# A change to a kernel

A Trainium2 kernel in raw Bass. Each change is traced through the code before it is run; then its result is given, and at the end why.

## The inputs

The reference program's inputs, by name, type and shape:

~~~text
x: float32 [12500, 32]
src: int32 [400000]
dst: int32 [400000]
edge_attr_10: float32 [400000, 10]
edge_attr_3: float32 [400000, 3]
edge_attr_32: float32 [400000, 32]
edge_weight: float32 [400000]
L1_gnn_u: float32 [1, 4]
L1_gnn_m1_g1: float32 [64]
L1_gnn_m1_b1: float32 [64]
L1_gnn_m1_w1: float32 [64, 64]
L1_gnn_m1_c1: float32 [64]
L1_gnn_m1_g2: float32 [64]
L1_gnn_m1_b2: float32 [64]
L1_gnn_m1_w2: float32 [64, 64]
L1_gnn_m1_c2: float32 [64]
L1_gnn_m1_g3: float32 [64]
L1_gnn_m1_b3: float32 [64]
L1_gnn_m1_w3: float32 [64, 64]
L1_gnn_m1_c3: float32 [64]
L1_gnn_m2_g1: float32 [96]
L1_gnn_m2_b1: float32 [96]
L1_gnn_m2_w1: float32 [96, 96]
L1_gnn_m2_c1: float32 [96]
L1_gnn_m2_g2: float32 [96]
L1_gnn_m2_b2: float32 [96]
L1_gnn_m2_w2: float32 [96, 96]
L1_gnn_m2_c2: float32 [96]
L1_gnn_m2_g3: float32 [96]
L1_gnn_m2_b3: float32 [96]
L1_gnn_m2_w3: float32 [96, 32]
L1_gnn_m2_c3: float32 [32]
L2_gnn_w: float32 [4, 32, 32]
L2_gnn_fc_w: float32 [1, 64]
L2_gnn_fc_b: float32 [1]
L2_gnn_bias: float32 [32]
L3_gnn_fc1_w1: float32 [10, 16]
L3_gnn_fc1_w2: float32 [16, 512]
L3_gnn_fc2_w1: float32 [10, 16]
L3_gnn_fc2_w2: float32 [16, 384]
~~~

## The kernel

This version passes the check below. Parts that the changes do not touch are left out, as marked.

~~~python
from contextlib import ExitStack
import numpy as np
import concourse.bass as bass
from concourse import mybir
P = 128
T = 5
SLOTS = 5
N, E, F = 12500, 400000, 32
NB = -(-N // P)
NP = NB * P
GROUPS = E // (P * T)
ITERS = GROUPS // SLOTS
# ... lines 13 to 21 left out
AX = mybir.AxisListType
EPS = 1e-5
SPAN = 16
STRIPS = 3
VT = 294
VR = VT * P
SCAN = VT // STRIPS
LONG = STRIPS * P
assert VR >= NP + E // SPAN and SCAN * STRIPS == VT and SCAN <= P
ONE, FULL = 1, 16
# ... lines 32 to 46 left out
def cut(ap, **sizes):
    return ap.rearrange("p (t w) -> p t w", **sizes)
# ... lines 49 to 66 left out
HALF_WINDOWS = 2 * NB
HALF_P = P // 2
WIDE = F + 1
SPLIT = 100
QUARTERS, QE = 4, T * P // 4
def first_hot(nc, m, g, j):
    return nc.vector.tensor_tensor(cut(m["onehot"][j][:, :], t=T), rep(m["keys"][:, bass.ds(T * g, T)], 2, P),
                                   rep(m["ps"][RAMP_BANK][:, 0:P], 1, T), ALU.is_equal)
def further_hot(nc, m, g, k):
    return nc.vector.scalar_tensor_tensor(cut(m["onehot_more"][:, :], t=T), rep(m["keys"][:, bass.ds(T * g, T)], 2, P),
                                          m["starts"][:, bass.ds(k, 1)], rep(m["ps"][RAMP_BANK][:, 0:P], 1, T),
                                          ALU.subtract, ALU.is_equal)
def half_window_of(nc, eng, m, s, g):
    eng.sem_inc(s["windows"], 1)
    word = eng.value_load(m["window"][0:1, bass.ds(g, 1)], min_val=0, max_val=2 ** 31 - 1)
    first = nc.s_assert_within(word & 255, 0, HALF_WINDOWS - 1, skip_runtime_bounds_check_because="a half window's number")
    n = nc.s_assert_within((word >> 8) & 127, 1, NB, skip_runtime_bounds_check_because="a group has one visit or more")
    further = nc.s_assert_within(word >> 15, 0, GROUPS * NB, skip_runtime_bounds_check_because="at most NB visits each")
    return first, n, further
def sums_done(nc, dve, m, s, last="added"):
    _, n, further = half_window_of(nc, dve, m, s, GROUPS - 1)
    before = further + GROUPS - 1
    dve.wait_ge(s[last], ONE + before + n)
def split_visits_dve(nc, dve, m, s, g, acc, width):
    first, n, further = half_window_of(nc, dve, m, s, g)
    before = further + g
    def add(k, at):
        dve.wait_ge(s["summed"], ONE + before + k + 1)
        dve.wait_ge(s["gained"], ONE + before + k)
        nc.vector.tensor_reduce(m["joined"][:, :], m["ps"][7][:, 0:PIECES * width].rearrange("p (k w) -> p w k", k=PIECES), AX.X, ALU.add
                                ).then_inc(s["added"], 1)
        dve.wait_ge(s["added"], ONE + before + k + 1)
        block = acc[:, bass.ds(at * width, width)]
        nc.vector.tensor_tensor(block, block, m["joined"][:, :], ALU.add).then_inc(s["gained"], 1)
# ... lines 101 to 104 left out
def visits_pe(nc, pe, m, s, g, j, rows, width):
    _, n, further = half_window_of(nc, pe, m, s, g)
    before = further + g
# ... lines 108 to 110 left out
            mm = nc.tensor.matmul(m["ps"][7][:, 0:width], hot[:, t * P:(t + 1) * P], rows[:, t, :],
                                  start=t == 0, stop=t == T - 1)
# ... lines 113 to 117 left out
def halves_sp(sp, m, s, width):
    odd, to = m["acc"], m["acc_moved"]
# ... lines 120 to 139 left out
def key_row_of(m, g, rows="key_rows"):
# ... lines 141 to 171 left out
                link(nc.vector.tensor_copy(before, m["ps"][5][0:GC, c:c + 1]))
# ... lines 173 to 194 left out
                nc.tensor.transpose(m["ps"][c][0:GC, 0:P], m["least"][:, cols], m["ident"][:, :])
                mm = nc.tensor.transpose(m["ps"][c][0:GC, P:2 * P], m["most"][:, cols], m["ident"][:, :])
            mm.then_inc(s["turned"], 1)
            pe.wait_ge(s["counted"], ONE + 1)
            nc.tensor.matmul(m["ps"][5][0:GC, 0:SLOTS], m["before"][0:GC, 0:GC], m["wide"][0:GC, :], start=True, stop=True)
            nc.tensor.matmul(m["ps"][6][0:GC, 0:SLOTS], m["ones"][0:GC, 0:GC], m["wide"][0:GC, :],
                             start=True, stop=True).then_inc(s["prefixed"], 1)
# ... lines 202 to 217 left out
                mm = nc.tensor.transpose(m["ps"][k][0:width, (i % 4) * P:(i % 4 + 1) * P], m["keys"][:, i * P:i * P + width],
                                         m["ident"][:, :])
        mm.then_inc(s["turned"], 1)
def turn_keys_act(nc, act, m, s, cols):
    whole_tiles, banks = full_rows(cols)
    for k in range(banks):
        act.wait_ge(s["turned"], ONE + k + 1)
        whole = min(4 * P, max(whole_tiles - 4 * k, 0) * P)
        to = m["rows_turned"][:, 4 * P * k:4 * P * (k + 1)]
# ... lines 227 to 307 left out
            nc.vector.tensor_scalar(m["before"][:, :], m["ramp"][:, :], m["part"][:, :], None, ALU.is_gt)
# ... lines 309 to 333 left out
                nc.tensor.matmul(m["ps"][k][:, 0:T * F], m["zeros"][:, :], m["zero_row"][:, 0:T * F], start=True, stop=False,
                                 skip_group_check=True)
            nc.tensor.matmul(m["ps"][3][:, 0:T * NB], m["zeros"][:, :], m["zero_row"][:, 0:T * NB], start=True, stop=False,
                             skip_group_check=True)
# ... lines 338 to 340 left out
                    pe.sem_inc(s["going"], 1)
                    for t in range(T):
                        mm = nc.tensor.matmul(m["ps"][3][:, t * NB:(t + 1) * NB], m["hot_low"][j][:, t * P:(t + 1) * P],
                                              m["hot_high"][j][:, t * NB:(t + 1) * NB],
                                              start=False, stop=False, skip_group_check=True)
                    mm.then_inc(s["counted"][j], 1)
                    pe.wait_ge(s["squared"], ONE + SLOTS * i + j + 1)
                    nc.tensor.matmul(m["ps"][1][:, 0:T * F], m["ones"][:, :], m["attr"][j][:, :],
                                     start=False, stop=False, skip_group_check=True)
                    nc.tensor.matmul(m["ps"][2][:, 0:T * F], m["ones"][:, :], m["attr_square"][j][:, :],
                                     start=False, stop=False, skip_group_check=True).then_inc(s["attr_used"][j], 1)
            nc.tensor.matmul(m["ps"][3][:, 0:T * NB], m["zeros"][:, :], m["zero_row"][:, 0:T * NB], start=False, stop=True,
                             skip_group_check=True).then_inc(s["histogram"], 1)
# ... lines 354 to 359 left out
        self.nc, self.m, self.s, self.per, self.first = nc, m, s, RANKED[stage], RANKED_FROM[stage]
        self.look, self.ramp = m["ps"][look_bank][:, 0:T * NB], ramp
    def at(self, i, n):
        return self.per * i + n
# ... lines 364 to 389 left out
        pe.sem_inc(s["going"], 1)
        for t in range(T):
            mm = nc.tensor.matmul(m["ps"][2 + t // 4][:, t % 4 * P:(t % 4 + 1) * P], m["hot_low"][n][:, t * P:(t + 1) * P],
                                  m["ident_half"][:, :], start=True, stop=True)
# ... lines 394 to 408 left out
        pe.sem_inc(s["going"], 1)
# ... lines 410 to 415 left out
            mm = nc.tensor.matmul(m["ps"][COUNT_BANK][:, wide], m["hot_low"][n][:, tile], m["hot_high"][n][:, wide],
                                  start=False, stop=False, skip_group_check=True)
# ... lines 418 to 430 left out
def stage_convolve(nc, m, s):
    W = F + 1
# ... lines 433 to 437 left out
        pe.sem_inc(s["going"], 1)
        for q in range(QUARTERS):
            rows = slice(32 * q, 32 * q + EMB)
            mm = nc.tensor.matmul(m["ps"][0][32 * q:32 * q + 2 * K16, 0:QE], m["w_hidden"][rows, :], m["emb"][j][rows, :], start=True, stop=True)
# ... lines 442 to 449 left out
    with nc.Block() as block:
        @block.vector
        def _(dve):
# ... lines 453 to 461 left out
            split = m["x_split"][:, :].rearrange("p (b w) -> p b w", w=SPLIT)
# ... lines 463 to 465 left out
            for k in range(PIECES):
                piece = split[:, :, WIDE * k:WIDE * k + F]
# ... lines 468 to 472 left out
            link(nc.vector.tensor_copy(m["ps"][RAMP_BANK][:, 0:P], m["ramp"][:, :]))
# ... lines 474 to 493 left out
            acc = m["acc"][:, 0:NB * W].rearrange("p (b w) -> p b w", w=W)
# ... lines 495 to 517 left out
            nc.tensor.matmul(m["ps"][COUNT_BANK][:, 0:T * NB], m["ident"][:, :], m["base"][:, :], start=True, stop=False,
                             skip_group_check=True)
# ... lines 520 to 551 left out
                sp.sem_inc(s["going_sp"], 1)
# ... lines 553 to 572 left out
        def _(pool):
            pool.wait_ge(s["stored"], 16)
            with pool.Fori(0, ITERS) as i:
                for j in range(SLOTS):
                    pool.wait_ge(s["indexed"][j], 16 * (i + 1))
                    pool.wait_ge(s["used"][j], ONE + i)
                    pool.sem_inc(s["going"], 1)
                    for t in range(T):
                        nc.gpsimd.indirect_dma_start(
                            out=m["rows"][j][:, t * SPLIT:(t + 1) * SPLIT], out_offset=None, in_=m["split_table"],
                            in_offset=bass.IndirectOffsetOnAxis(ap=m["index"][j][:, t:t + 1], axis=0),
# ... lines 584 to 586 left out
CHUNK = 500
# ... lines 588 to 601 left out
def stage_bases(nc, m, s):
# ... lines 603 to 605 left out
    with nc.Block() as block:
        @block.vector
        def _(dve):
# ... lines 609 to 618 left out
            link(nc.vector.tensor_copy(total, m["ps"][1][:, 0:NB]))
            link(nc.vector.tensor_copy(near, total))
            d = 1
            to, at = far, near
            while d < NB:
                link(nc.vector.tensor_copy(to[:, 0:d], at[:, 0:d]))
                link(nc.vector.tensor_tensor(to[:, d:NB], at[:, d:NB], at[:, 0:NB - d], ALU.add))
                to, at = at, to
                d *= 2
            link(nc.vector.tensor_tensor(at, at, total, ALU.subtract))
            link(nc.vector.tensor_tensor(at, at, m["ps"][0][:, 0:NB], ALU.add))
# ... lines 630 to 636 left out
            nc.tensor.matmul(m["ps"][0][:, 0:NB], m["before"][:, :], m["spans"][:, :], start=True, stop=True)
            nc.tensor.matmul(m["ps"][1][:, 0:NB], m["ones"][:, :], m["spans"][:, :], start=True, stop=True).then_inc(s["prefixed"], 1)
def stage_edges_first(nc, m, s):
# ... lines 640 to 643 left out
    with nc.Block() as block:
# ... lines 645 to 666 left out
        def _(pool):
            pool.wait_ge(s["stored"], 16)
            with pool.Fori(0, ITERS) as i:
                for j in range(SLOTS):
                    pool.wait_ge(s["indexed"][j], 16 * (i + 1))
                    pool.wait_ge(s["turned"][j], ONE + i)
                    pool.sem_inc(s["going"], 1)
                    for t in range(T):
                        nc.gpsimd.indirect_dma_start(
                            out=m["rows"][j][:, t * C2:t * C2 + F], out_offset=None, in_=m["x_table"],
                            in_offset=bass.IndirectOffsetOnAxis(ap=m["index"][j][:, t:t + 1], axis=0),
# ... lines 678 to 689 left out
                nc.vector.tensor_copy(row[:, 0:F], m["ps"][0][0:1, k * F:(k + 1) * F])
# ... lines 691 to 704 left out
                nc.vector.tensor_copy(m["flipped"][k][:, 0:512], m["ps"][0][0:C2, :])
                nc.vector.tensor_copy(m["flipped"][k][:, 512:], m["ps"][1][0:C2, 0:P]).then_inc(s["flipped"], 1)
# ... lines 707 to 742 left out
        def _(pe):
# ... lines 744 to 753 left out
            def turn(i, j):
# ... lines 755 to 758 left out
                for t in range(T):
                    to = m["ps"][t // 4][0:C2, (t % 4) * P:(t % 4 + 1) * P]
                    mm = nc.tensor.transpose(to, m["rows"][j][:, t * C2:(t + 1) * C2], m["ident"][:, :])
                mm.then_inc(s["turned"][j], 1)
            def multiply(i, j):
# ... lines 764 to 767 left out
                flipped = m["flipped"][j % 2]
# ... lines 769 to 777 left out
XA = F + HEADS
# ... lines 779 to 800 left out
def stage_edges_second(nc, m, s):
    W = H + 1
    bank = lambda j: m["ps"][PRODUCT_BANKS[j]][:, 0:T * H]
    pieces = lambda j: m["pieces"][j][:, :].rearrange("p (t k w) -> p t k w", t=T, k=PIECES)
    piece = lambda j, k: pieces(j)[:, :, k, 0:H]
# ... lines 806 to 974 left out
def stage_nodes(nc, m, s):
    W = H + 1
    SW = SLAB * P
    with nc.Block() as block:
# ... lines 979 to 1087 left out
        def _(pe):
# ... lines 1089 to 1108 left out
            for layer in range(3):
# ... lines 1110 to 1118 left out
                with pe.Fori(0, NCHUNKS) as c:
# ... lines 1120 to 1122 left out
                    to = m["ps"][0][0:wide, 0:CHUNK]
# ... lines 1124 to 1136 left out
PIECES = 3
def stage_attention_tables(nc, m, s):
    with nc.Block() as block:
# ... lines 1140 to 1201 left out
        def _(dve):
# ... lines 1203 to 1246 left out
            turned = m["ps"][4][:, 0:STRIPS * SCAN].rearrange("p (c q) -> p q c", q=SCAN)
# ... lines 1248 to 1254 left out
            rest = m["left"][:, :].rearrange("p (b c) -> p b c", c=XA)
            pieces = m["row_pieces"][:, :].rearrange("p (b k c) -> p b k c", k=PIECES, c=XA)
# ... lines 1257 to 1260 left out
def stage_attention_scatter(nc, m, s):
    OWN = PIECES * XA
    OF_BANK = ((0, 3), (3, T))
    banks = lambda j, k: m["ps"][2 * (j % 3) + k]
    owned = lambda j, t: banks(j, t // 3)[:, (t % 3) * OWN:(t % 3 + 1) * OWN]
    of_window = lambda w: m["row_pieces"][:, bass.ds(w * OWN, OWN)]
    def turned_further_dve(dve, i, j):
        _, n, further = half_window_of(nc, dve, m, s, SLOTS * i + j)
# ... lines 1269 to 1285 left out
    def own_pe(pe, i, j):
        g = SLOTS * i + j
        first, n, further = half_window_of(nc, pe, m, s, g)
# ... lines 1289 to 1358 left out
def stage_attention_weigh(nc, m, s):
# ... lines 1360 to 1366 left out
    def weigh(eng, j, first, last):
        v, first, last = first // SPAN, first % SPAN, (last - 1) % SPAN + 1
# ... lines 1369 to 1401 left out
    with nc.Block() as block:
# ... lines 1403 to 1411 left out
        def _(pool):
            def owns(i, j):
# ... lines 1414 to 1416 left out
                for v in range(VG):
                    nc.gpsimd.indirect_dma_start(
                        out=m["own"][j][:, v * HEADS:(v + 1) * HEADS], out_offset=None, in_=m["own_dram"],
                        in_offset=bass.IndirectOffsetOnAxis(ap=m["source_now"][j][:, v:v + 1], axis=0),
# ... lines 1421 to 1553 left out
def stage_attention_unite(nc, m, s):
    W = HF + HEADS
# ... lines 1556 to 1592 left out
    with nc.Block() as block:
# ... lines 1594 to 1610 left out
        def _(dve):
# ... lines 1612 to 1623 left out
            acc = m["acc"][:, 0:NB * W].rearrange("p (b w) -> p b w", w=W)
# ... lines 1625 to 1676 left out
U8, K16 = 8, 16
# ... lines 1678 to 1681 left out
ST = 5 * U8
TP_BEHIND, TP_AHEAD = 3, 2
def turn_words_dve(nc, link, m):
    window, words, first, visits = m["window"][0:1, :], m["turn_words"][0:1, :], m["row_first"][0:1, :], m["row_visits"][0:1, :]
# ... lines 1686 to 1696 left out
def stage_directions(nc, m, s):
    with nc.Block() as block:
        @block.sync
        def _(sp):
# ... lines 1701 to 1704 left out
            for c in range(3):
                to = slice((c + 1) * P, (c + 2) * P)
# ... lines 1707 to 1710 left out
            for dotted in range(2):
                for u in range(U8):
                    rows = m["w_second"][K16 * u:K16 * (u + 1), 4 * U8 * dotted:4 * U8 * (dotted + 1)]
                    for k in range(2):
                        part = m["conv_w2"][:, (1 - k) * P:(2 - k) * P].rearrange("k (o e n) -> k o e n", e=2, n=U8)[:, :, dotted, u]
                        sp.dma_start(rows[:, k * U8:(k + 1) * U8], part, allow_slow_non_contiguous=True).then_inc(s["weights"], 16)
                    part = m["conv_w2"][:, 256 + 64 * dotted:320 + 64 * dotted].rearrange("k (o n) -> k o n", n=U8)[:, :, u]
                    sp.dma_start(rows[:, 2 * U8:3 * U8], part, allow_slow_non_contiguous=True).then_inc(s["weights"], 16)
            sp.wait_ge(s["permuted"], ONE + 2)
            sp.dma_start(m["squared"][0:HALF_P, NB * F:HALF_WINDOWS * F], m["tmp"][HALF_P:P, :]).then_inc(s["halves_in"], 16)
            sp.dma_start(m["squared"][HALF_P:P, NB * F:(HALF_WINDOWS - 1) * F], m["tmp"][0:HALF_P, F:NB * F]).then_inc(s["halves_in"], 16)
            sp.dma_start(m["x_table"].rearrange("(b p) f -> p b f", p=P), m["tmp"][:, :].rearrange("p (b f) -> p b f", f=F)).then_inc(s["stored"], 16)
            sp.wait_ge(s["aimed"], ONE + 1)
            sp.dma_start(m["dirs_dram"], m["dirs"][:, :]).then_inc(s["stored"], 16)
            sp.wait_ge(s["stored"], 32)
        @block.vector
        def _(dve):
# ... lines 1728 to 1730 left out
            nc.vector.memset(m["squared"][HALF_P:P, (HALF_WINDOWS - 1) * F:HALF_WINDOWS * F], 0.0).then_inc(s["cleared"], 1)
            x = m["x"][:, :].rearrange("p (b f) -> p b f", f=F)
            to = m["tmp"][:, :].rearrange("p (b f) -> p b f", f=F)
            nc.vector.tensor_copy(to[:, :, 0:24].rearrange("p b (c w) -> p b c w", c=3),
                                  x[:, :, U8:F].rearrange("p b (w c) -> p b c w", c=3)).then_inc(s["permuted"], 1)
            nc.vector.tensor_copy(to[:, :, 24:F], x[:, :, 0:U8]).then_inc(s["permuted"], 1)
# ... lines 1737 to 1741 left out
            dve.wait_ge(s["halves_in"], 32)
            for k in range(PIECES):
                piece = m["x_pieces"][:, :].rearrange("p (b e k w) -> p b e k w", e=4, k=PIECES, w=U8)[:, :, :, k, :]
                piece, rest = (v.rearrange("p b e w -> p (b e) w") for v in (piece, left))
# ... lines 1746 to 1754 left out
            dve.wait_ge(s["weights"], 16 * (8 + 6 * U8))
# ... lines 1756 to 1764 left out
            link(nc.vector.tensor_scalar(m["unit_sum"][:, 0:U8], m["ramp"][:, 0:U8], m["unit"][:, P:P + 1], None, ALU.is_equal))
# ... lines 1766 to 1773 left out
HALVES = ((0, 3 * P), (3 * P, 2 * P))
def stage_tensor_product(nc, m, s):
    W = F
    CHUNKS = 4
    blocks = lambda: m["u"][:, :].rearrange("p (t b w) -> p t b w", t=T, b=4)
    axes = lambda j: m["axes"][j][:, :].rearrange("p (t c) -> p t c", c=3)
    columns = lambda half: slice(HALVES[half][0], sum(HALVES[half]))
    bank_pair = lambda at, width: m["banks"][:, at * 512:(at + 2) * 512].rearrange("p (k e) -> p k e", k=2)[:, :, 0:width]
# ... lines 1782 to 1788 stand in the diff
        return [ROUNDS * r + 1 + k for k in range(ROUNDS)]
    def at(i, j, off):
        return i + (j + off) // SLOTS, (j + off) % SLOTS
    def there(i, j, off):
        return not isinstance(i, int) or 0 <= SLOTS * i + j + off < GROUPS
    def hot(g, k):
        return nc.vector.scalar_tensor_tensor(cut(m["onehot_more"][:, :], t=T), rep(m["keys"][:, bass.ds(T * g, T)], 2, P),
                                              m["starts"][:, bass.ds(k, 1)], rep(m["ramp"][:, :], 1, T), ALU.subtract, ALU.is_equal)
    def words_of(eng, g):
        eng.sem_inc(s["windows"], 1)
        word = eng.value_load(m["window"][32:33, bass.ds(g, 1)], min_val=0, max_val=2 ** 30)
        block = lambda v: nc.s_assert_within(v, 0, HALF_WINDOWS - 1, skip_runtime_bounds_check_because="a half window's number")
        visits = lambda v: nc.s_assert_within(v, 0, NB, skip_runtime_bounds_check_because="a group's visits")
        return block(word & 255), visits((word >> 15) & 127), block(word >> 22), visits((word >> 8) & 127)
    def turn_words(eng, i, j):
        g = SLOTS * i + j
        if isinstance(i, int) and not 0 <= g < GROUPS:
# ... lines 1806 to 1816 stand in the diff
        if again:
            sp.wait_ge(s["gated"], ONE + g - SLOTS + 1)
        sp.dma_start(m["key_row"][j % 3][:, :], key_row_of(m, g, "dst_rows")).then_inc(s["key_in"][j], 16)
        sp.dma_start(m["axes"][j][:, :], m["dirs_dram"][:, bass.ds(g * 3 * T, 3 * T)]).then_inc(s["axes_in"][j], 16)
        sp.dma_start(m["strength"][j][:, :], m["edge_weight"][:, bass.ds(g * T, T)]).then_inc(s["axes_in"][j], 16)
        if again:
            sp.wait_ge(s["doubled"], ONE + CHUNKS * (g - SLOTS + 1))
        for k, name in enumerate(("h1", "h2")):
# ... lines 1825 to 1845 stand in the diff
    def act_outputs(act, i, j, half):
        act.wait_ge(s["contracted"], ONE + 2 * (SLOTS * i + j) + half + 1)
        nc.scalar.copy(m["outputs"][:, columns(half)], m["ps"][1][:, 0:HALVES[half][1]]).then_inc(s["outputs_out"], 1)
# ... lines 1849 to 1851 left out
    def act_units(act, i, j, half):
        act.wait_ge(s["unit_sums"], ONE + 2 * (SLOTS * i + j) + half + 1)
        nc.scalar.copy(m["units"][half][:, :], m["ps"][1][:, 0:HALVES[half][1]]).then_inc(s["units_out"], 1)
    def act_turn(act, i, j):
# ... lines 1856 to 1861 left out
        if there(i, j, -1):
            act_outputs(act, *at(i, j, -1), 1)
        if there(i, j, -2):
# ... lines 1865 to 1874 stand in the diff
        g = SLOTS * i + j
        u, r = blocks(), axes(j)
        part = m["dots"][:, :].rearrange("p (t c w) -> p t c w", t=T, c=3)
        dve.wait_ge(s["copied"][j], ONE + i + 1)
        dve.wait_ge(s["owned"], ONE + g + 1)
        nc.vector.tensor_reduce(m["u"][:, :].rearrange("p (b w) -> p b w", w=F)[:, :, K16 + U8:F],
                                m["ps"][0][:, 0:T * OWN].rearrange("p (b k w) -> p b w k", k=PIECES, w=U8), AX.X, ALU.add).then_inc(s["joined"], 1)
        dve.wait_ge(s["joined"], ONE + g + 1)
        dve.wait_ge(s["axes_in"][j], 32 * (i + 1))
        nc.vector.tensor_tensor(part, u[:, :, 0:3, K16:2 * K16], rep(r, 3, K16), ALU.mult).then_inc(s["multiplied"], 1)
        nc.vector.tensor_tensor(u[:, :, 0:3, 0:K16], rep(u[:, :, 3, K16:2 * K16], 2, 3), rep(r, 3, K16), ALU.mult)
        dve.wait_ge(s["multiplied"], ONE + g + 1)
        nc.vector.tensor_reduce(u[:, :, 3, 0:K16], part.rearrange("p t c w -> p t w c"), AX.X, ALU.add).then_inc(s["prepared"], 1)
    def dve_first(dve, i, j, half):
# ... lines 1889 to 1891 left out
        for pair in range(2):
            dve.wait_ge(s["brackets"], ONE + CHUNKS * (SLOTS * i + j) + 2 * half + pair + 1)
            nc.vector.tensor_tensor(m["first"][2 * half + pair][:, :].rearrange("p (k e) -> p k e", k=2), bank_pair(4 + 2 * pair, width),
                                    rep(m["h1"][j][:, columns(half)], 1, 2), ALU.mult).then_inc(s["weighted"], 1)
# ... lines 1896 to 1902 left out
    def dve_totals(dve, i, j):
# ... lines 1904 to 1907 left out
        summed = cut(m["summed"][:, :], t=T)
        dve.wait_ge(s["returned"], ONE + g + 1)
        dve.wait_ge(s["prepared"], ONE + (min(g + 4, GROUPS) if isinstance(i, int) else g + 4))
        nc.vector.tensor_tensor(along, out[:, :, 1:4, 0:K16], rep(r, 3, K16), ALU.mult).then_inc(s["along"], 1)
        nc.vector.tensor_tensor(vectors, rep(out[:, :, 0, K16:K16 + U8], 2, 3), rep(r, 3, U8), ALU.mult).then_inc(s["vector_parts"], 1)
        dve.wait_ge(s["along"], ONE + g + 1)
        nc.vector.tensor_reduce(summed, along.rearrange("p t c w -> p t w c"), AX.X, ALU.add).then_inc(s["totalled"], 1)
        dve.wait_ge(s["vector_parts"], ONE + g + 1)
        nc.vector.tensor_tensor(vectors, vectors, out[:, :, 1:4, K16:K16 + U8], ALU.add).then_inc(s["vectored"], 1)
        dve.wait_ge(s["totalled"], ONE + g + 1)
        nc.vector.tensor_tensor(cut(m["unbounded"][:, :], t=T), summed, out[:, :, 0, 0:K16], ALU.add).then_inc(s["summed_up"], 1)
# ... lines 1919 to 1924 left out
    def dve_rows(dve, i, j):
        g = SLOTS * i + j
        rows = cut(m["rows"][j][:, :], t=T)
        dve.wait_ge(s["vectored"], ONE + g + 1)
        dve.wait_ge(s["gated"], ONE + g + 1)
        nc.vector.tensor_tensor(rows[:, :, K16:ST].rearrange("p t (w c) -> p t c w", c=3),
                                m["vectors"][:, :].rearrange("p (t c w) -> p t c w", t=T, c=3),
                                rep(rows[:, :, 0:U8], 2, 3), ALU.mult).then_inc(s["edge_rows"], 1)
    def dve_turned_further(dve, i, j, n):
        def turned(k):
            return nc.vector.tensor_scalar(m["turned_more"][:, :], m["key_row"][j % 3][:, :], m["part_at"][:, k], None, ALU.is_equal)
        with dve.If(n > 1):
            _, visits, further = half_window_of(nc, dve, m, s, SLOTS * i + j)
            dve.wait_ge(s["key_in"][j], 16 * (i + 1))
            turned(slice(1, 2)).then_inc(s["more_turned"], 1)
            with dve.If(visits > 2), dve.Fori(2, visits) as k:
                dve.wait_ge(s["more_owned"], ONE + further + k - 1)
                turned(bass.ds(k, 1)).then_inc(s["more_turned"], 1)
            dve.wait_ge(s["more_owned"], ONE + further + visits - 1)
            dve.sem_inc(s["going_dve"], 1)
# ... lines 1945 to 1970 stand in the diff
        if there(i, j, 0):
            dve_first(dve, i, j, 0)
# ... lines 1973 to 1981 stand in the diff
            dve_first(dve, i, j, 1)
        if there(i, j, -3):
            dve_further_visits(dve, *at(i, j, -3), n)
# ... lines 1985 to 1991 left out
    def pe_brackets(pe, i, j, half):
        g = SLOTS * i + j
        pe.wait_ge(s["flipped"], ONE + 2 * g + half + 1)
        for chunk in range(CHUNKS):
            if chunk % 2 == 0 and not (isinstance(i, int) and g == 0):
# ... lines 1997 to 2000 left out
            if chunk % 2:
                mm.then_inc(s["brackets"], 1)
    def pe_units(pe, i, j, half):
# ... lines 2004 to 2007 left out
        for chunk in range(CHUNKS):
            if chunk % 2 == 0:
                pe.wait_ge(s["weighted"], ONE + CHUNKS * g + 2 * half + chunk // 2 + 1)
# ... lines 2011 to 2014 left out
    def pe_spread(pe, i, j, half):
        g = SLOTS * i + j
        pe.wait_ge(s["units_out"], ONE + 2 * g + half + 1)
        for chunk in range(CHUNKS):
            if chunk % 2 == 0 and not (isinstance(i, int) and g == GROUPS - 1 and half == 1):
                pe.wait_ge(s["weighted"], ONE + CHUNKS * g + 2 * half + chunk // 2 + 3)
# ... lines 2021 to 2040 left out
    def pe_turn_inputs(pe, i, j, half):
        g = SLOTS * i + j
        pe.wait_ge(s["prepared"], ONE + g + 1)
        pe.wait_ge(s["flipped"], ONE + 2 * g + half)
        first, width = HALVES[half]
        for t in range(width // P):
            mm = nc.tensor.transpose(m["ps"][0][:, t * P:(t + 1) * P], m["u"][:, first + t * P:first + (t + 1) * P], m["ident"][:, :])
        mm.then_inc(s["turned"], 1)
    def pe_return(pe, i, j):
        g = SLOTS * i + j
        pe.wait_ge(s["outputs_out"], ONE + 2 * g + 2)
        pe.wait_ge(s["summed_up"], ONE + g)
        for t in range(T):
            mm = nc.tensor.transpose(m["ps"][2 + t // 4][:, t % 4 * P:(t % 4 + 1) * P], m["outputs"][:, t * P:(t + 1) * P], m["ident"][:, :])
# ... lines 2055 to 2069 stand in the diff
            pe.wait_ge(s["first_added"], ONE + SLOTS * i + j + 1)
            if not (isinstance(i, int) and SLOTS * i + j == GROUPS - 1):
                pe.wait_ge(s["summed_up"], ONE + SLOTS * i + j + 2)
# ... lines 2073 to 2079 stand in the diff
        of_block = lambda b: m["x_pieces"][:, bass.ds(b * OWN, OWN)]
        pe.wait_ge(s["turned_in"][j], 16 * (i + 1))
        if not (isinstance(i, int) and g == 0):
            pe.wait_ge(s["flipped"], ONE + 2 * g)
        pe.sem_inc(s["going"], 1)
        for t in range(T):
            mm = nc.tensor.matmul(owned(t), m["hot_turned"][j % 3][:, t * P:(t + 1) * P], of_block(first), start=t == 0, stop=True,
                                  skip_group_check=True)
        mm.then_inc(s["owned"], 1)
    def pe_own_further(pe, i, j, n):
        g = SLOTS * i + j
        of_block = lambda b: m["x_pieces"][:, bass.ds(b * OWN, OWN)]
        with pe.If(n > 1):
            begin, visits, further = half_window_of(nc, pe, m, s, g)
            with pe.Fori(1, visits) as k:
                b = nc.s_assert_within(begin + k, 0, HALF_WINDOWS - 1, skip_runtime_bounds_check_because="visits end in the last window")
                pe.wait_ge(s["more_turned"], ONE + further + k)
                pe.sem_inc(s["going"], 1)
                for t in range(T):
                    mm = nc.tensor.matmul(owned(t), m["turned_more"][:, t * P:(t + 1) * P], of_block(b), start=False, stop=True,
                                          skip_group_check=True)
                mm.then_inc(s["more_owned"], 1)
# ... lines 2102 to 2129 left out
            pe_first_visit(pe, *at(i, j, -2))
        if there(i, j, 2):
            pe_own_further(pe, *at(i, j, 2), n_ahead)
    with nc.Block() as block:
# ... lines 2134 to 2143 stand in the diff
            sp.wait_ge(s["finished"], ONE + 1)
            sp.dma_start(m["out"], m["x"][:, :]).then_inc(s["stored"], 16)
# ... lines 2146 to 2161 stand in the diff
            act_turn(act, -1, SLOTS - 1)
            for j in range(SLOTS):
                act_turn(act, 0, j)
            with act.Fori(0, (ITERS - 2) // ROUNDS) as r:
# ... lines 2166 to 2174 left out
        def _(dve):
            nc.vector.memset(m["acc"][:, :], 0.0).then_inc(s["added_up"], 1)
            dve.wait_ge(s["added_up"], ONE + 1)
# ... lines 2178 to 2184 left out
                    for j in range(SLOTS):
                        dve_turn(dve, i, j)
            for j in range(SLOTS):
                dve_turn(dve, ITERS - 1, j)
# ... lines 2189 to 2196 stand in the diff
            link(nc.vector.tensor_tensor(m["x"][:, :], m["x"][:, :], m["acc"][:, 0:NB * W], ALU.add))
            dve.wait_ge(s["halves_in"], 32)
            link(nc.vector.tensor_tensor(m["x"][:, :], m["x"][:, :], m["tmp"][:, :], ALU.add))
            layer_norm(nc, dve, link, s, 1, cubed(m["x"]), cubed(m["tmp"]), m["mean"][:, :], m["root"][:, :])
            nc.vector.nop().then_inc(s["finished"], 1)
        @block.tensor
        def _(pe):
            first, n, _ = half_window_of(nc, pe, m, s, 0)
            pe_own(pe, 0, 0, first)
# ... lines 2206 to 2217 left out
def build(nc, d):
    with ExitStack() as ctx:
# ... lines 2220 to 2232 left out
        def sb(name, cols, dt=F32, parts=P, into=None):
            t = (into or ctx).enter_context(nc.sbuf_tensor(f"{name}_{nc.next_id()}", [parts, cols], dt))
            m[name] = t
            return t
        def hot_tiles(scope, dt, n=SLOTS):
            sb("keys", COLS, into=scope); sb("onehot_more", T * P, dt, into=scope)
            m["onehot"] = [scope.enter_context(nc.sbuf_tensor(f"onehot_{nc.next_id()}", [P, T * P], dt)) for k in range(n)]
        taken, primed = [], [0]
        def sems(stage, plain, slotted=""):
# ... lines 2242 to 2245 left out
            def sem(name, slot=""):
# ... lines 2247 to 2251 left out
                elif name not in FROM_ZERO:
                    nc.sync.sem_inc(taken[-1], ONE)
# ... lines 2254 to 2261 left out
        m["banks"] = ctx.enter_context(nc.psum_tensor("banks", [P, 8 * 512], F32))
# ... lines 2263 to 2275 left out
        with ExitStack() as scope:
# ... lines 2277 to 2298 left out
            with ExitStack() as turns:
# ... lines 2300 to 2310 left out
                with ExitStack() as inner:
                    m["rows"] = [inner.enter_context(nc.sbuf_tensor(f"rows{j}", [P, T * SPLIT], BF16)) for j in range(SLOTS)]
                    m["index"] = [inner.enter_context(nc.sbuf_tensor(f"index{j}", [P, T], I32)) for j in range(SLOTS)]
# ... lines 2314 to 2322 left out
            with ExitStack() as inner:
# ... lines 2324 to 2328 left out
                m["flipped"] = [inner.enter_context(nc.sbuf_tensor(f"flipped{k}", [C2, T * P], F32)) for k in range(2)]
# ... lines 2330 to 2332 left out
                stage_edges_first(nc, m, sems("first", RANK_SEMS + " step to_root rooted going stored weights node_sums totals rowed columns folded shifted biased multiplied flipped lifted a1_made counted", "gathered indexed turned attr_in a1_out src_row_in"))
# ... lines 2334 to 2342 left out
        with ExitStack() as inner:
# ... lines 2344 to 2358 left out
            stage_nodes(nc, m, sems("nodes", "step to_root rooted going weights cleared turned slab product bent lifted biased turned_back summed totals folded w3_made w3_out flipped agged agg_out measured shifted added unmarked marked numbered scattered"))
# ... lines 2360 to 2364 left out
        with ExitStack() as scope:
# ... lines 2366 to 2375 left out
            with ExitStack() as inner:
# ... lines 2377 to 2381 left out
                stage_attention_scatter(nc, m, sems("att_scatter", "going going_sp going_dve going_pool windows owned joined more_owned more_turned",
                                                    "turned_in key_in place_now scattered"))
        with ExitStack() as inner:
            for name, cols, dt in (("rows", VG * SPAN * XA, F32), ("logits", VG * SPAN * HEADS, F32), ("weighed", VG * SPAN * HF, F32), ("own", VG * HEADS, F32),
                                   ("most", VG * HEADS, F32), ("source_now", VG, I32), ("vec", VG * HF, F32)):
                m[name] = [inner.enter_context(nc.sbuf_tensor(f"{name}_{nc.next_id()}", [P, cols], dt)) for j in range(VSLOTS)]
            stage_attention_weigh(nc, m, sems("att_weigh", "going_pool most sums owned bent topped shifted exped weighed pool_weighed totalled summed",
                                              "row_in own_in source_now rows_free vec_out"))
        with ExitStack() as inner:
# ... lines 2391 to 2395 left out
            stage_attention_tops(nc, m, sems("att_tops", "step turned edged edges_turned rowed edges_back fallen turned_back made"))
        with ExitStack() as inner:
            W = HF + HEADS
            sb("acc", (NB + 1) * W, into=inner); sb("total", NB * HEADS, into=inner); sb("slab", SLAB * P, into=inner)
            sb("slab_turned", SLAB * P, into=inner); sb("sb_w_in", F, into=inner); sb("sb_bias", F, into=inner); sb("ramp_two", 2 * P, into=inner)
            for name, cols in (("vec", VG * HF), ("rows", VG * W), ("hot", VG * 2 * P)):
                m[name] = [inner.enter_context(nc.sbuf_tensor(f"{name}_{nc.next_id()}", [P, cols], F32)) for j in range(VSLOTS)]
            stage_attention_unite(nc, m, sems("att_unite", "to_root rooted weights step going going_sp slab turned flipped result result_out windows numbered scaled summed added",
# ... lines 2404 to 2410 stand in the diff
            sb("x_pieces", HALF_WINDOWS * PIECES * F, BF16, into=scope); sb("part_at", NB, into=scope)
            with ExitStack() as inner:
                sb("dirs", COLS * 3, into=inner)
                sb("squared", max(COLS * 3, HALF_WINDOWS * F), into=inner); sb("length", COLS, into=inner)
                sb("unit_int", P + 1, I32, into=inner); sb("unit", P + 1, into=inner)
                stage_directions(nc, m, sems("dirs", "halves_in aimed loaded weights stored step cleared permuted to_root rooted"))
            with ExitStack() as inner:
                for name, cols, dt in (("index", T, I32), ("axes", T * 3, F32), ("strength", T, F32), ("h1", T * P, F32), ("h2", T * P, F32), ("rows_x", T * F, F32),
                                       ("rows", T * ST, F32)):
                    m[name] = [inner.enter_context(nc.sbuf_tensor(f"{name}_{nc.next_id()}", [P, cols], dt)) for _ in range(SLOTS)]
                m["hot_half"] = [inner.enter_context(nc.sbuf_tensor(f"hot_half{j}", [P, T * P], BF16)) for j in range(SLOTS)]
                m["u_turned"] = [inner.enter_context(nc.sbuf_tensor(f"u_turned{k}", [P, T * P], F32)) for k in range(3)]
                m["first"] = [inner.enter_context(nc.sbuf_tensor(f"first{q}", [P, 2 * HALVES[q // 2][1]], F32)) for q in range(4)]
                m["second"] = [inner.enter_context(nc.sbuf_tensor(f"second{p}", [P, 2 * T * P], F32)) for p in range(2)]
                m["units"] = [inner.enter_context(nc.sbuf_tensor(f"units{h}", [P, HALVES[h][1]], F32)) for h in range(2)]
                for name, cols in (("u", T * P), ("outputs", T * P), ("dots", T * 48), ("summed", T * K16),
# ... lines 2427 to 2435 stand in the diff
    a = np.asarray(a)
    return np.ascontiguousarray(a.reshape(GROUPS, P, T, -1).transpose(1, 0, 2, 3).reshape(P, -1))
def laid_out(x, src, dst, edge_attr_10, edge_attr_3, edge_attr_32, edge_weight, **w):
# ... lines 2439 to 2445 left out
    out = dict(
        x_in=np.ascontiguousarray(x_in.reshape(NB, P, F).transpose(1, 0, 2).reshape(P, -1)),
        src=by_group(src), dst=by_group(dst), pairs=by_group(np.stack([src, dst], 1)),
        src_rows=np.ascontiguousarray(np.asarray(src).reshape(GROUPS, P, T).transpose(0, 2, 1).reshape(GROUPS, -1)),
        edge_attr=by_group(edge_attr_32), edge_vec=by_group(edge_attr_3), edge_weight=by_group(edge_weight),
        edge_emb=np.ascontiguousarray(np.asarray(edge_attr_10).reshape(GROUPS, P, T, EMB).transpose(3, 0, 2, 1).reshape(EMB, -1)),
# ... lines 2452 to 2493 left out
~~~

## The check

Each version is built for the chip and then run in the instruction-level simulator with its race detector on. The run must end, and the outputs must be finite and agree with the reference within bounds. A version can fail by a data race, a semaphore race, a deadlock, NaN or inf, wrong values, a read of memory that it has not written, or a refusal by the build. The simulator fills memory that was never written with NaN and refuses most reads of bytes that still belong to an earlier tile.

## Change 1, to the kernel above

~~~diff
--- before.py
+++ after.py
@@ -1782,7 +1782,10 @@
     returned = lambda: m["banks"][:, 2 * 512:2 * 512 + T * P].rearrange("p (t c w) -> p t c w", t=T, c=CHUNKS)
     OWN = PIECES * F
     owned = lambda t: m["ps"][0][:, t * OWN:(t + 1) * OWN]
-    sums_at = lambda k: m["ps"][3][:, P + k * W:P + (k + 1) * W]
+    WP = PIECES * W
+    sums_at = lambda k: m["ps"][3][:, P + k * WP:P + (k + 1) * WP]
+    pieces = lambda j: m["pieces"][j][:, :].rearrange("p (t e) -> p t e", t=T)
+    piece = lambda j, k: pieces(j)[:, :, k * W:(k + 1) * W]
     ROUNDS = 3
     assert (ITERS - 2) % ROUNDS == 0
     def rounds_of(r):
@@ -1806,11 +1809,13 @@
             first, n, _ = half_window_of(nc, eng, m, s, g + 2 if g < 0 else g - 3)
             return first, n, first, n
         return words_of(eng, g)
+    def sp_index(sp, i, j):
+        sp.wait_ge(s["copied"][j], ONE + i)
+        sp.dma_start(m["index"][j][:, :], m["src"][:, bass.ds((SLOTS * i + j) * T, T)]).then_inc(s["indexed"][j], 16)
     def sp_group(sp, i, j, again):
         g = SLOTS * i + j
-        if again:
-            sp.wait_ge(s["copied"][j], ONE + i)
-        sp.dma_start(m["index"][j][:, :], m["src"][:, bass.ds(g * T, T)]).then_inc(s["indexed"][j], 16)
+        if there(i, j, 2) and (again or j >= SLOTS - 2):
+            sp_index(sp, *at(i, j, 2))
         if again or j >= 3:
             sp.wait_ge(s["owned"], ONE + g - 1)
         sp.dma_start(m["hot_turned"][j % 3][:, :], m["turned_dram"][bass.ds(g, 1)].rearrange("g p e -> (g p) e")).then_inc(s["turned_in"][j], 16)
@@ -1825,21 +1830,46 @@
             sp.dma_start(m[name][j][:, :],
                          m["hidden_dram"][bass.ds(g, 1), K16 * k:K16 * (k + 1), :].rearrange("g h e -> (g h) e").unsqueeze(0).broadcast_to([U8, K16, T * P])
                          ).then_inc(s["hidden_in"][j], 16)
+        if there(i, j, -1):
+            sp_hot(sp, *at(i, j, -1), again)
+    def sp_hot(sp, i, j, again):
+        g = SLOTS * i + j
         if again:
-            sp.wait_ge(s["hot_whole"], ONE + g - SLOTS + 1)
+            sp.wait_ge(s["first_summed"], ONE + g - SLOTS + 1)
             sp.sem_inc(s["going_sp"], 1)
         sp.dma_start(m["hot_half"][j][:, :], m["hot_dram"][bass.ds(g, 1)].rearrange("g p e -> (g p) e")).then_inc(s["hot_in"][j], 16)
+    def pool_gather(pool, i, j):
+        pool.wait_ge(s["indexed"][j], 16 * (i + 1))
+        pool.wait_ge(s["copied"][j], ONE + i)
+        pool.sem_inc(s["going_pool"], 1)
+        for t in range(T):
+            nc.gpsimd.indirect_dma_start(
+                out=m["rows_x"][j][:, t * F:(t + 1) * F], out_offset=None, in_=m["x_table"],
+                in_offset=bass.IndirectOffsetOnAxis(ap=m["index"][j][:, t:t + 1], axis=0),
+            ).then_inc(s["gathered"][j], 16)
+    def pool_pieces(pool, i, j):
+        g = SLOTS * i + j
+        pool.wait_ge(s["piece"], ONE + g + 1)
+        rest = cut(m["rest"][:, :], t=T)
+        nc.gpsimd.tensor_tensor(rest, cut(m["rows"][j][:, :], t=T)[:, :, U8:ST], piece(j, 0), ALU.subtract).then_inc(s["rest"], 1)
+        pool.wait_ge(s["second_piece"], ONE + g + 1)
+        nc.gpsimd.tensor_tensor(piece(j, 2), rest, piece(j, 1), ALU.subtract).then_inc(s["split"], 1)
+    def pool_turn(pool, i, j):
+        if there(i, j, 3):
+            pool_gather(pool, *at(i, j, 3))
+        if there(i, j, -4):
+            pool_pieces(pool, *at(i, j, -4))
     def act_inputs(act, i, j):
         act.wait_ge(s["gathered"][j], 16 * T * (i + 1))
         act.wait_ge(s["turned"], ONE + 2 * (SLOTS * i + j))
         rows = m["rows_x"][j][:, :].rearrange("p (t b w) -> p t b w", t=T, b=4)
         nc.scalar.copy(blocks()[:, :, :, K16:K16 + U8], rows).then_inc(s["copied"][j], 1)
-    def act_hot(act, i, j):
-        g = SLOTS * i + j
-        act.wait_ge(s["hot_in"][j], 16 * (i + 1))
-        if not (isinstance(i, int) and g < 2):
-            act.wait_ge(s["first_summed"], ONE + g - 1)
-        nc.scalar.copy(m["onehot"][j % 3][:, :], m["hot_half"][j][:, :]).then_inc(s["hot_whole"], 1)
+    def act_first_piece(act, i, j):
+        act.wait_ge(s["edge_rows"], ONE + SLOTS * i + j + 1)
+        nc.scalar.copy(piece(j, 0), cut(m["rows"][j][:, :], t=T)[:, :, U8:ST]).then_inc(s["piece"], 1)
+    def act_second_piece(act, i, j):
+        act.wait_ge(s["rest"], ONE + SLOTS * i + j + 1)
+        nc.scalar.copy(piece(j, 1), cut(m["rest"][:, :], t=T)).then_inc(s["second_piece"], 1)
     def act_flip(act, i, j, half):
         act.wait_ge(s["turned"], ONE + 2 * (SLOTS * i + j) + half + 1)
         nc.scalar.copy(m["u_turned"][j % 3][:, columns(half)], m["ps"][0][:, 0:HALVES[half][1]]).then_inc(s["flipped"], 1)
@@ -1865,10 +1895,12 @@
             act_tanh(act, *at(i, j, -2))
         if there(i, j, 1):
             act_flip(act, *at(i, j, 1), 1)
+        if there(i, j, -2):
+            act_first_piece(act, *at(i, j, -2))
         if there(i, j, 0):
             act_units(act, i, j, 1)
-        if there(i, j, -1):
-            act_hot(act, *at(i, j, -1))
+        if there(i, j, -2):
+            act_second_piece(act, *at(i, j, -2))
         if there(i, j, 2):
             act_inputs(act, *at(i, j, 2))
     def dve_front(dve, i, j):
@@ -1945,26 +1977,36 @@
     def dve_add(sums, to):
         block = m["acc"][:, bass.ds(to * W, W)]
         return nc.vector.tensor_tensor(block, block, sums, ALU.add)
-    def dve_first_visit(dve, i, j, first, n):
+    def dve_join_sums(k):
+        return nc.vector.tensor_reduce(m["joined"][:, k * W:(k + 1) * W], sums_at(k).rearrange("p (k w) -> p w k", k=PIECES), AX.X, ALU.add)
+    def dve_first_visit(dve, i, j, n):
         g = SLOTS * i + j
         if not (isinstance(i, int) and g == GROUPS - 1):
             dve.wait_ge(s["returned"], ONE + g + 2)
         dve.wait_ge(s["first_summed"], ONE + g + 1)
-        dve_add(sums_at(0), first).then_inc(s["first_added"], 1)
+        dve_join_sums(0).then_inc(s["first_added"], 1)
         with dve.If(n > 1):
             hot(g, 1).then_inc(s["more_hot"], 1)
+    def dve_first_gain(dve, i, j, first):
+        g = SLOTS * i + j
+        dve.wait_ge(s["first_added"], ONE + g + 1)
+        dve_add(m["joined"][:, 0:W], first).then_inc(s["first_gained"], 1)
     def dve_further_visits(dve, i, j, n):
         g = SLOTS * i + j
-        add = dve_add
         with dve.If(n > 1):
             begin, visits, further = half_window_of(nc, dve, m, s, g)
             block_of_visit = lambda k: nc.s_assert_within(begin + k, 0, HALF_WINDOWS - 1, skip_runtime_bounds_check_because="visits end in the last window")
             with dve.If(visits > 2), dve.Fori(2, visits) as k:
                 dve.wait_ge(s["summed"], ONE + further + k - 1)
-                add(sums_at(1), block_of_visit(k - 1)).then_inc(s["added"], 1)
+                dve_join_sums(1).then_inc(s["added"], 1)
+                dve.wait_ge(s["added"], ONE + further + k - 1)
+                dve_add(m["joined"][:, W:2 * W], block_of_visit(k - 1)).then_inc(s["gained"], 1)
                 hot(g, k).then_inc(s["more_hot"], 1)
+                dve.wait_ge(s["gained"], ONE + further + k - 1)
             dve.wait_ge(s["summed"], ONE + further + visits - 1)
-            add(sums_at(1), block_of_visit(visits - 1)).then_inc(s["added"], 1)
+            dve_join_sums(1).then_inc(s["added"], 1)
+            dve.wait_ge(s["added"], ONE + further + visits - 1)
+            dve_add(m["joined"][:, W:2 * W], block_of_visit(visits - 1)).then_inc(s["gained"], 1)
     def dve_turn(dve, i, j):
         if there(i, j, -3) or there(i, j, 2):
             first, n, _, n_ahead = turn_words(dve, i, j)
@@ -1973,9 +2015,11 @@
         if there(i, j, 1):
             dve_front(dve, *at(i, j, 1))
         if there(i, j, -3):
-            dve_first_visit(dve, *at(i, j, -3), first, n)
+            dve_first_visit(dve, *at(i, j, -3), n)
         if there(i, j, -1):
             dve_second(dve, *at(i, j, -1), 1)
+        if there(i, j, -3):
+            dve_first_gain(dve, *at(i, j, -3), first)
         if there(i, j, -2):
             dve_totals(dve, *at(i, j, -2))
         if there(i, j, 0):
@@ -2055,15 +2099,15 @@
         mm.then_inc(s["returned"], 1)
     def pe_product(to, rows, hot):
         for t in range(T):
-            mm = nc.tensor.matmul(to, hot[:, t * P:(t + 1) * P], rows[:, t, U8:ST], start=t == 0, stop=t == T - 1)
+            mm = nc.tensor.matmul(to, hot[:, t * P:(t + 1) * P], rows[:, t, :], start=t == 0, stop=t == T - 1)
         return mm
     def pe_first_visit(pe, i, j):
         g = SLOTS * i + j
-        pe.wait_ge(s["edge_rows"], ONE + g + 1)
-        pe.wait_ge(s["hot_whole"], ONE + g + 1)
+        pe.wait_ge(s["split"], ONE + g + 1)
+        pe.wait_ge(s["hot_in"][j], 16 * (i + 1))
         pe.wait_ge(s["first_added"], ONE + g)
         pe.wait_ge(s["summed_up"], ONE + g + 1)
-        pe_product(sums_at(0), cut(m["rows"][j][:, :], t=T), m["onehot"][j % 3]).then_inc(s["first_summed"], 1)
+        pe_product(sums_at(0), pieces(j), m["hot_half"][j]).then_inc(s["first_summed"], 1)
     def pe_further_visits(pe, i, j, n):
         with pe.If(n > 1):
             _, visits, further = half_window_of(nc, pe, m, s, SLOTS * i + j)
@@ -2073,7 +2117,7 @@
             pe.sem_inc(s["going"], 1)
             with pe.Fori(1, visits) as k:
                 pe.wait_ge(s["more_hot"], ONE + further + k)
-                pe_product(sums_at(1), cut(m["rows"][j][:, :], t=T), m["onehot_more"]).then_inc(s["summed"], 1)
+                pe_product(sums_at(1), pieces(j), m["onehot_more"]).then_inc(s["summed"], 1)
                 pe.wait_ge(s["added"], ONE + further + k)
     def pe_own(pe, i, j, first):
         g = SLOTS * i + j
@@ -2134,10 +2178,15 @@
         @block.sync
         def _(sp):
             for j in range(SLOTS):
+                sp_index(sp, 0, j)
+            for j in range(SLOTS):
                 sp_group(sp, 0, j, False)
-            with sp.Fori(1, ITERS) as i:
+            with sp.Fori(1, ITERS - 1) as i:
                 for j in range(SLOTS):
                     sp_group(sp, i, j, True)
+            for j in range(SLOTS):
+                sp_group(sp, ITERS - 1, j, True)
+            sp_hot(sp, ITERS - 1, SLOTS - 1, True)
             sp.wait_ge(s["all_added"], ONE + 1)
             sp.dma_start(m["tmp"][HALF_P:P, :], m["acc"][0:HALF_P, NB * W:HALF_WINDOWS * W]).then_inc(s["halves_in"], 16)
             sp.dma_start(m["tmp"][0:HALF_P, W:NB * W], m["acc"][HALF_P:P, NB * W:(HALF_WINDOWS - 1) * W]).then_inc(s["halves_in"], 16)
@@ -2146,16 +2195,17 @@
             sp.wait_ge(s["stored"], 16)
         @block.gpsimd
         def _(pool):
-            with pool.Fori(0, ITERS) as i:
+            for j in range(3):
+                pool_gather(pool, 0, j)
+            for j in range(SLOTS):
+                pool_turn(pool, 0, j)
+            with pool.Fori(1, ITERS - 1) as i:
                 for j in range(SLOTS):
-                    pool.wait_ge(s["indexed"][j], 16 * (i + 1))
-                    pool.wait_ge(s["copied"][j], ONE + i)
-                    pool.sem_inc(s["going_pool"], 1)
-                    for t in range(T):
-                        nc.gpsimd.indirect_dma_start(
-                            out=m["rows_x"][j][:, t * F:(t + 1) * F], out_offset=None, in_=m["x_table"],
-                            in_offset=bass.IndirectOffsetOnAxis(ap=m["index"][j][:, t:t + 1], axis=0),
-                        ).then_inc(s["gathered"][j], 16)
+                    pool_turn(pool, i, j)
+            for j in range(SLOTS):
+                pool_turn(pool, ITERS - 1, j)
+            for j in range(4):
+                pool_pieces(pool, *at(ITERS, j, -4))
         @block.scalar
         def _(act):
             act_inputs(act, 0, 0)
@@ -2189,8 +2239,8 @@
             for j in range(3):
                 dve_turn(dve, ITERS, j)
             _, n, further = half_window_of(nc, dve, m, s, GROUPS - 1)
-            dve.wait_ge(s["first_added"], ONE + GROUPS)
-            dve.wait_ge(s["added"], ONE + further + n - 1)
+            dve.wait_ge(s["first_gained"], ONE + GROUPS)
+            dve.wait_ge(s["gained"], ONE + further + n - 1)
             link = Chain(dve, s["step"])
             cubed = lambda t: t[:, :].rearrange("p (b f) -> p b f", f=F)
             nc.vector.memset(m["tmp"][0:HALF_P, 0:W], 0.0).then_inc(s["all_added"], 1)
@@ -2404,7 +2454,7 @@
                                               "vec_in"))
         attention.close()
         with ExitStack() as scope:
-            hot_tiles(scope, F32, 3); sb("turned_more", T * P, BF16, into=scope)
+            hot_tiles(scope, BF16, 0); sb("turned_more", T * P, BF16, into=scope)
             m["hot_turned"] = [scope.enter_context(nc.sbuf_tensor(f"hot_turned_{nc.next_id()}", [P, T * P], BF16)) for k in range(3)]
             m["key_row"] = [scope.enter_context(nc.sbuf_tensor(f"key_row_{nc.next_id()}", [P, T * P], F32)) for k in range(3)]
             sb("w_tensor", 512, into=scope); sb("w_second", 8 * U8, into=scope); sb("unit_sum", F, into=scope); sb("unit_spread", P, into=scope)
@@ -2427,9 +2477,10 @@
                                    ("unbounded", T * K16), ("bounded", T * K16), ("vectors", T * 24)):
                     sb(name, cols, into=inner)
                 m["along"] = m["dots"]
-                sb("acc", HALF_WINDOWS * F, into=inner)
+                sb("acc", HALF_WINDOWS * F, into=inner); sb("joined", 2 * F, into=inner); sb("rest", T * F, into=inner)
+                m["pieces"] = [inner.enter_context(nc.sbuf_tensor(f"pieces{j}", [P, T * PIECES * F], BF16)) for j in range(SLOTS)]
                 stage_tensor_product(nc, m, sems(
-                    "tp", "hot_whole halves_in all_added going_sp going_dve joined owned more_owned more_turned step to_root rooted finished stored added_up going going_pool multiplied prepared turned flipped brackets weighted "
+                    "tp", "piece rest second_piece split first_gained gained halves_in all_added going_sp going_dve joined owned more_owned more_turned step to_root rooted finished stored added_up going going_pool multiplied prepared turned flipped brackets weighted "
                     "unit_sums units_out spread doubled contracted outputs_out returned along vector_parts totalled vectored summed_up bounded gated edge_rows "
                     "windows first_summed first_added more_hot summed added", "gathered indexed axes_in hidden_in copied key_in hot_in turned_in"))
 def by_group(a):
~~~

### Trace

1. The diff, in order.
- `sums_at(k)` becomes 96 columns in bank 3: columns 128:224 and 224:320. `pieces(j)` and `piece(j, k)` view a new bf16 tile.
- `sp_index` is split out of `sp_group` and runs two groups ahead. `sp_hot` runs one group behind and is gated by `first_summed`.
- `pool_gather`, `pool_pieces` and `pool_turn` put two subtractions per group on Pool (`rest`, `piece(j,2)`).
- `act_hot` is removed. `act_first_piece` and `act_second_piece` are added.
- DVE now joins three pieces into `joined`, then adds that into `acc`. Its new semaphores are `first_gained` and `gained`.
- PE multiplies `pieces(j)` by `hot_half[j]` or by a bf16 `onehot_more`.
- The SP and Pool loops get new prologues and tails. The final DVE waits, allocations and semaphore names change.

2. Shapes and space. W = 32, so WP = 96. `rows[:, :, U8:ST]` is columns 8:40, 32 wide, equal to `piece(j,0)`. `pieces[j]` holds 5·96 = 480 bf16 elements. `rearrange("p (k w) -> p w k", k=3)` on 96 columns gives 32x3, reduced to the 32 columns of `joined`. Bank 3 ends at column 320 of 512, and `returned` uses only its first 128. Per partition, three fp32 one-hots (7680 B) and half of `onehot_more` (1280 B) go away. Added are 4800 + 256 + 640 B, so the space shrinks.

3. Operand rules. Both matmul operands are bf16 in SBUF with PSUM in fp32. Pool's two subtractions touch only `rows`, `rest` and `pieces`, all in SBUF. The join has one PSUM input and an fp32 output. The one-hots are exact in bf16, and three bf16 pieces carry about 24 bits, so values stay near fp32.

4. SP index coverage. The prologue loads groups 0 to 4. `sp_group(0,3)` loads 5, `sp_group(0,4)` loads 6, `sp_group(1,0)` loads 7. The middle trip i, j=3 loads (i+1, 0). In the last trip j = 0..2 load slots 2..4 and `there` stops j = 3, 4. Each group is loaded once. Group 7 overwrites `index[2]` after `copied[2] >= ONE+1`, and that copy waited for `gathered`. This closes.

5. SP hot coverage. `sp_group(0,0)` has no predecessor, (0,1) loads hot 0, and (1,0) loads group 4 with a wait of ONE + 0. The tail call loads the last one. For overwriting slot j at group g, `first_summed >= ONE + g - 4` means group g-5 has been multiplied. Only the first visit reads `hot_half`, so the reuse is safe.

6. Pool coverage. Gathers 0, 1, 2 come first and then turn τ gathers τ+3. The last pair is (ITERS-1, 3) and (ITERS-1, 4). Pieces start at turn (0,4) with group 0. Trip i=1, j=0 gives group 1, turn (ITERS-1,4) gives (ITERS-1,0), and the tail gives slots 1..4. Nothing is doubled or missed.

7. Is `rest`, a single buffer, overwritten early? `rest(g+1)` waits for `piece` of g+1, which Act issues after `second_piece(g)`. The Trainium skill's PSUM page calls the ScalarE and VectorE queues strict FIFO, and this kernel's own `prepared` increment covers the unmarked `tensor_tensor` before it. Pool's `piece(j,2)` also reads `rest`, and the next Pool write waits for `piece` of g+1, which follows `edge_rows` of g+1; DVE issues that after waiting for `first_summed` of g, which PE raises after its wait on `split(g)`. Within one group, the read of `rest` follows `second_piece`, which Act raises only after waiting on `rest`. No cross-core read arises.

8. Reuse of `pieces(j)` and `rows(j)` at g+5. Act writes `piece(j,0)` after `edge_rows` of g+5. DVE issues that after its turn g+3, where it waited for `first_summed` of g and for the last `summed` of g, so PE has finished reading. DVE rewrites `rows(j)` after `first_summed(g)`, which follows `split(g)`, so Pool has finished. Act's own later writes into `pieces(j)` follow its wait on `edge_rows` of g+5, which follows `first_summed(g)` and `split(g)`, and `split(g)` follows Pool's wait on `second_piece` of g. All are covered.

9. `acc` ordering. Formerly PE's wait on `first_added` ordered the adds; now that semaphore marks only the join. Can the gain of g+1 read `acc` before an earlier gain lands? The skill's Vector page warns that the drain does not make a same-engine read-after-write safe. `dve_first_gain` waits for `first_added` of its own join, issued after every earlier gain, so FIFO completion covers them. The further gains each wait on `added` from a join issued after the first gain. The `gained` wait guards the loop.

10. `joined` ordering. Columns 0:32 are read by the gain. Before the next `join(0)`, `dve_totals` waits on `along`, issued after the gain; at turn (ITERS,1) totals still runs for GROUPS-1. Columns 32:64 are rewritten only after the next group's `first_added` wait, or after `gained` inside the loop. Safe.

11. Bank 3. The join replaces the add as the only DVE reader of the sums, and `first_added` and `added` come from that join. PE still waits on those and on `summed_up`; DVE still waits on `returned >= ONE+g+2`. There is no new overlap with PE writes.

12. Deadlock. Act turn g+2 waits on `rest(g)`. Pool turn g+4 first gathers g+7, needing `indexed` of g+7 and `copied` of g+2. `copied(g+2)` comes from Act turn g. SP reaches `sp_index(g+7)` after `sp_group(g+4)`, whose waits are `copied` of g+1, owned up to g+2, gated and doubled up to g-1, and `sp_hot(g+3)` on `first_summed` of g-2. All are earlier. PE `first_visit(g)` in turn g+2 waits on `split(g)`, which follows the last part of Act turn g+2.

13. Does `act_first_piece` before `act_units(…,1)` close a ring? It needs `edge_rows(g)` from DVE turn g+2. DVE needs half 1 units of g+2 through `dve_second(-1, 1)` in turn g+3. The exact places of `dve_rows` and PE's further visits are left out, so this cannot be closed completely; the printed waits show no ring.

14. Ending. DVE waits for `first_gained` of all groups and `gained >= ONE + further + n - 1`, then raises `all_added`. SP reads `acc` only after that. Six semaphore names are added and one is removed, with no sign of exhausting the semaphores.

15. Weighing. No race, coverage gap or illegal operand was found. The riskiest new access is the read-modify-write of `acc` by the gains, closed by `dve.wait_ge(s["first_added"], ONE + g + 1)` and the `added` waits. The remaining risk is a hang through the unseen turn order. The forecast is a pass.

Verdict before the run: it passes the check (chance of passing: 82 in 100).

### Result

The version passed the check. It also gave the right result on a Trainium2 chip.

## Why change 1 passed

A near version deadlocked:

~~~text
DeadlockException: Deadlock detected!
simulate(): machine quiescent with 6 timeline(s) still parked — deadlock:
  Core 0: PL waits for SP, SP waits for DVE, DVE waits for ACT, ACT waits for PL.
  The program has branches, so an instruction said to be still to come may never run.
  Core 0: PL is stuck at I-12199 (EventSemaphore, just before kernel.py:1844): tp_indexed2 (Sem156) is 16 and must be >= 32. SP I-11925 (DMACopy, kernel.py:1816) would add 16, but comes 13 instructions after I-25908, where SP is stuck.
[cut]
~~~

From that version to this one:

~~~diff
--- before.py
+++ after.py
@@ -1810,9 +1810,11 @@
             return first, n, first, n
         return words_of(eng, g)
+    def sp_index(sp, i, j):
+        sp.wait_ge(s["copied"][j], ONE + i)
+        sp.dma_start(m["index"][j][:, :], m["src"][:, bass.ds((SLOTS * i + j) * T, T)]).then_inc(s["indexed"][j], 16)
     def sp_group(sp, i, j, again):
         g = SLOTS * i + j
-        if again:
-            sp.wait_ge(s["copied"][j], ONE + i)
-        sp.dma_start(m["index"][j][:, :], m["src"][:, bass.ds(g * T, T)]).then_inc(s["indexed"][j], 16)
+        if there(i, j, 2) and (again or j >= SLOTS - 2):
+            sp_index(sp, *at(i, j, 2))
         if again or j >= 3:
             sp.wait_ge(s["owned"], ONE + g - 1)
@@ -2177,8 +2179,12 @@
         def _(sp):
             for j in range(SLOTS):
+                sp_index(sp, 0, j)
+            for j in range(SLOTS):
                 sp_group(sp, 0, j, False)
-            with sp.Fori(1, ITERS) as i:
+            with sp.Fori(1, ITERS - 1) as i:
                 for j in range(SLOTS):
                     sp_group(sp, i, j, True)
+            for j in range(SLOTS):
+                sp_group(sp, ITERS - 1, j, True)
             sp_hot(sp, ITERS - 1, SLOTS - 1, True)
             sp.wait_ge(s["all_added"], ONE + 1)
~~~

The easiest place to break is the ring SP, Pool, ACT, DVE. In Pool's turn 4, `pool_gather` for group 7 comes before `pool_pieces` for group 0, so `rest` of group 0 depends on the index of group 7.

In the near version that index load sat at the head of `sp_group` for group 7. It was therefore behind all of `sp_group` for group 6, including `gated >= ONE + 2`. The message shows Pool needing `tp_indexed2` at 32, with the DMACopy 13 instructions after SP's stuck wait. It does not name that wait; `gated` is likely.

By the printed lines, ACT's turn 2 stops in `act_second_piece`, which waits for `rest` of group 0, before `act_inputs` for group 4. DVE's turn 3 then stops in `dve_front`, which waits for `copied` of group 4. This matches "DVE waits for ACT, ACT waits for PL".

Here `sp_index(sp, *at(i, j, 2))` issues group 7's index at the head of group 5. Its own wait is `copied` of group 2, from ACT's turn 0. Before it stands `sp_group` for group 4, whose only reuse waits are `copied` of group 1, for the index of group 6, and `owned >= ONE + 3`. The indices of groups 0 to 4 are loaded before the groups start. The rule comes from the code: an in-order SP must not hold a prefetch behind waits that need the prefetch's consumer.

The trace in hindsight. The forecast was right. Step 12 decided it: its counts recompute, with `owned` up to g+2, `gated` and `doubled` up to g-1, `first_summed` up to g-2, and `copied(g+2)` from ACT's turn g. One clause is false: "which follows the last part of Act turn g+2". `act_second_piece` is followed there by `act_inputs`, and Pool finishes `split(g)` in its turn g+4. The step also did not follow the link through `dve_front`, where DVE waits for `copied` and hence for ACT.

Step 13 rested partly on left-out lines and placed `edge_rows(g)` in DVE's turn g+2 without a printed call. The pass settles its doubt about a hang for this run. The order of the `acc` gains in step 9 and the reuse of `joined` in step 10 hold by the printed waits.

To carry over. When a change puts compute behind gathers on the same Pool queue, trace for one real group which SP waits stand before the index DMA that the gather needs. Check that none of them depends, through DVE and ACT, on the compute behind that gather.
